# A change to a kernel

A Trainium2 kernel in raw Bass. Each change is traced through the code before it is run; then its result is given, and at the end why.

## The inputs

From the reference program:

~~~python
kernel_name = 'mk_cond_resid_d2_seqx_r4_1578d0'
~~~

The reference program's inputs, by name, type and shape:

~~~text
x: float32 [8, 256, 1024]
condB_coeff: float32 [8]
itok_B_0_23: int32 [8]
mask_Bx4096x4096_ik1: int32 [8, 1024, 1024]
L0_cond_W: float32 [1024, 1024]
L0_cond_b: float32 [1024]
L1_cond_W: float32 [1024, 1024]
L1_cond_b: float32 [1024]
L1_cond_lora_As: float32 [32, 1024, 16]
L1_cond_lora_Bs: float32 [32, 16, 1024]
~~~

## The kernel

This version passes the check below. Parts that the changes do not touch are left out, as marked.

~~~python
from contextlib import ExitStack
import concourse.bass as bass
from concourse import mybir
ALU = mybir.AluOpType
ACT = mybir.ActivationFunctionType
F32 = mybir.dt.float32
F32R = mybir.dt.float32r
I32 = mybir.dt.int32
P = 128
BANK = 512
RING = 6
SCALING = 2.0
def cond_residual_two_layers(nc, x, cols, slot_ids, mask, w0, w1, b1, lora_a, lora_b, out):
    NB, XG, _, PAIR, T = x.shape
    KT = XG * PAIR
    D = KT * P
    SLOTS, _, _, R = lora_a.shape
    ST = T // P
    HALF = D // 2
    HT = KT // 2
    HALVED = 4
    FIRST = 2
    B_HI, B_ALL = 6 * R, 7 * R
    assert PAIR * T == BANK == HALF and PAIR == 2 and ST == 2 and XG == 4 and R == 16
    assert HT < RING < KT and FIRST == 2 and NB > FIRST + 1
    Y11, Y21, Y12, Y22 = range(4)
    S1, S4, V12, S3, S2 = 1, 2, 4, 5, 6
    Y_ORDER = (Y11, S3, V12, Y22, S1, S2, S4)
    W11, W12, W21, W22, T1, T2, T4 = range(7)
    T3 = W12
    T_SUMS = [(T1, k) for k in range(HT)] + [(T3, 0), (T2, 0), (T3, 1), (T2, 1), (T4, 0), (T4, 1)]
    T_ORDER = [(t, c) for t in (T1, T3, T4, T2) for c in range(2)]
    with ExitStack() as ctx:
        def sb(name, shape, dt):
            return ctx.enter_context(nc.sbuf_tensor(name, shape, dt))
        def sem(name):
            return ctx.enter_context(nc.semaphore(name))
        ident = sb("ident", [P, P], F32)
        cols_all = sb("cols_all", [P, NB + KT], F32)
        coeff_all, b0_cols = cols_all[:, 0:NB], cols_all[:, NB:NB + KT]
        coeff_two = sb("coeff_two", [P, NB], F32)
        coeff_neg = sb("coeff_neg", [P, NB], F32)
        ids = sb("ids", [1, NB], I32)
        a_raw = sb("a_raw", [P, KT + HT, R], F32)
        a_parts = sb("a_parts", [P, KT + HT, 2, R], F32R)
        h_stack = sb("h_stack", [P, T], F32R)
        b_tmp = sb("b_tmp", [P, HALF], F32R)
        w1_at = nc.sbuf_top - 2 * 7 * HT * HALF * 4
        w1_size = 7 * HT * HALF * 4
        w1_raw = [nc.alloc_sbuf_tensor_at(f"w1_raw{n}", [P, 7, HT, HALF], F32, offset=w1_at + n * w1_size) for n in range(2)]
        w1_two = [nc.alloc_sbuf_tensor_at(f"w1_two{n}", [P, 7, HT, HALF], F32R, offset=w1_at + n * w1_size) for n in range(2)]
        ring_at = w1_at - 2 * RING * D * 4
        ring_raw = nc.alloc_sbuf_tensor_at("ring_raw", [P, 2, RING, D], F32, offset=ring_at)
        ring = nc.alloc_sbuf_tensor_at("ring", [P, 2, RING, D], F32R, offset=ring_at)
        wc_hi, wc_lo = ring[:, 0], ring[:, 1]
        w0_at, sums, mask_at = ring_raw[:, 0], ring_raw[:, 1], ring_raw[:, 1].bitcast(I32)
        x_at = ring_at - KT * 2 * T * 4
        x_both = nc.alloc_sbuf_tensor_at("x_both", [P, XG, 2, PAIR, T], F32, offset=x_at)
        x_two = nc.alloc_sbuf_tensor_at("x_two", [P, XG, 2, PAIR, T], F32R, offset=x_at)
        x_raw = x_both[:, :, 1]
        y_at = x_at - 7 * HT * 2 * P * 4
        y_raw = nc.alloc_sbuf_tensor_at("y_raw", [P, 7, HT, 2, P], F32, offset=y_at)
        y_two = nc.alloc_sbuf_tensor_at("y_two", [P, 7, HT, 2, P], F32R, offset=y_at)
        b_at = y_at - D * 4
        b_raw = nc.alloc_sbuf_tensor_at("b_raw", [P, D], F32, offset=b_at)
        b_stack = nc.alloc_sbuf_tensor_at("b_stack", [P, D], F32R, offset=b_at)
        z_at = b_at - ST * D * 4
        z_rows = nc.alloc_sbuf_tensor_at("z_rows", [P, ST, D], F32, offset=z_at)
        b1_raw = nc.alloc_sbuf_tensor_at("b1_raw", [KT, P], F32, offset=z_at)
        b1_parts = nc.alloc_sbuf_tensor_at("b1_parts", [KT, 2, P], F32R, offset=z_at + P * 4)
        fill_ones = nc.alloc_sbuf_tensor_at("fill_ones", [P, T], F32, offset=z_at + BANK * 4)
        fill_zeros = nc.alloc_sbuf_tensor_at("fill_zeros", [P, D], F32, offset=z_at + D * 4)
        assert nc.sbuf_base <= z_at, (nc.sbuf_base, z_at)
        banks = [ctx.enter_context(nc.psum_tensor(f"bank{j}", [P, BANK], F32)) for j in range(8)]
        SETS = ((5, 6, 7, 0), (1, 2, 3, 4))
        cols_in = sem("cols_in")
        ids_in = sem("ids_in")
        b1_in = sem("b1_in")
        w0_first = [sem(f"w0_first{u}") for u in range(HALVED)]
        mask_first = [sem(f"mask_first{u}") for u in range(HALVED)]
        x_in = [sem(f"x_in{g}") for g in range(XG)]
        w0_in = [sem(f"w0_in{j}") for j in range(RING)]
        ring_in = [sem(f"ring_in{j}") for j in range(RING)]
        w1_in = [sem(f"w1_in{k}") for k in range(KT)]
        w22_in = [sem(f"w22_in{c}") for c in range(2)]
        w21_in = [sem(f"w21_in{c}") for c in range(2)]
        a_in = sem("a_in")
        b_in = sem("b_in")
        z_out = [sem(f"z_out{s}") for s in range(ST)]
        ident_zero = sem("ident_zero")
        ident_done = sem("ident_done")
        coeff_done = sem("coeff_done")
        fill_done = sem("fill_done")
        stacks_set = sem("stacks_set")
        w0_diag = sem("w0_diag")
        w1_diag = sem("w1_diag")
        t_diag = sem("t_diag")
        b1_hi_done = sem("b1_hi_done")
        b1_lo_done = sem("b1_lo_done")
        b1_done = sem("b1_done")
        a_diff_done = sem("a_diff_done")
        a_hi_done = sem("a_hi_done")
        a_lo_done = sem("a_lo_done")
        b_hi_done = sem("b_hi_done")
        b_tmp_done = sem("b_tmp_done")
        b_lo_done = sem("b_lo_done")
        w1_hi_done = sem("w1_hi_done")
        w1_lo_done = sem("w1_lo_done")
        w12_copied = sem("w12_copied")
        t_sum_done = sem("t_sum_done")
        t_hi_done = sem("t_hi_done")
        t_lo_done = sem("t_lo_done")
        x_hi_done = sem("x_hi_done")
        x_lo_done = sem("x_lo_done")
        sum_done = sem("sum_done")
        wc_hi_done = sem("wc_hi_done")
        wc_lo_done = sem("wc_lo_done")
        block_used = sem("block_used")
        y_full = sem("y_full")
        y_copied = sem("y_copied")
        y_sum_done = sem("y_sum_done")
        s_done = sem("s_done")
        y_hi_done = sem("y_hi_done")
        y_lo_done = sem("y_lo_done")
        h_full = sem("h_full")
        h_hi_done = sem("h_hi_done")
        h_lo_done = sem("h_lo_done")
        w12_read = sem("w12_read")
        p_full = sem("p_full")
        p_copied = sem("p_copied")
        p_added = sem("p_added")
        z_full = sem("z_full")
        z_done = sem("z_done")
        z_added = sem("z_added")
        out_v = out.rearrange("b (s p) n -> b s p n", p=P)
        w1_u = w1.rearrange("k p o -> p k o")
        def pair(b, u):
            return (u + PAIR) % XG if b == 0 and u < HT else u % HT
        def slot(buf, e):
            return buf[:, e % RING, :].rearrange("p (k o) -> p k o", k=PAIR)
        def entry(b, k):
            return KT * b + k
        def has_diagonal(b, k):
            return pair(b, k) // PAIR == k // HT
        def diagonals(b, k, h=1):
            if b == 0 and k < HALVED:
                return PAIR * (k - PAIR) + h + 1
            return PAIR + HT * b + (k + 1 if k < PAIR else k + 1 - HT)
        def need(eng, s, n):
            if n > 0:
                eng.wait_ge(s, n)
        def mask_landed(eng, e):
            eng.wait_ge(ring_in[e % RING], 16 * (e // RING + 1))
        def w0_landed(eng, e):
            eng.wait_ge(w0_in[e % RING], 16 * (e // RING + 1))
        def parts(b, k, h=1):
            return 2 * k + h + 1 if b == 0 and k < HALVED else KT * b + k + HALVED + 1
        def first_bank(o):
            return banks[SETS[1][o % HT]][:, 0:T]
        def layer0_bank(b, o):
            return banks[SETS[(b + o // HT) % 2][o % HT]]
        def layer1_bank(b, i):
            return banks[SETS[b % 2][i]]
        def h_bank(b):
            return banks[SETS[1][3] if b == 0 else SETS[(b + 1) % 2][0]]
        def by_rows(ap):
            return ap.rearrange("p (s t) -> p s t", s=ST)
        def y_count(b, o):
            return KT * b + o + 1
        def block_read(eng, b, k):
            if k < 0:
                b, k = b - 1, k + KT
            if k % HT == HT - 1:
                eng.wait_ge(y_full, y_count(b, k))
            else:
                eng.wait_ge(block_used, (KT - 2) * b + (k + 1 if k < HT else k))
        def winograd(b):
            return b >= FIRST
        def y_rows(o):
            return slice(Y11, Y21 + 1) if o < HT else slice(Y12, Y22 + 1)
        def y_parts(b, n):
            if winograd(b):
                return KT + XG * (FIRST - 1) + len(Y_ORDER) * (b - FIRST) + Y_ORDER.index(n) + 1
            return n + 1 if b == 0 else KT + XG * (b - 1) + n // PAIR + 1
        def s_count(b, n):
            return 4 * (b - FIRST) + (S3, S1, S2, S4).index(n) + 1
        def t_sums(t, i):
            return T_SUMS.index((t, i)) + 1
        def t_count(t, c):
            return T_ORDER.index((t, c)) + 1
        def t_raw(t):
            return w1_raw[0][:, T4] if t == T3 else w1_raw[1][:, t]
        def z_rows_of(b, i):
            return ((1, 1), (1, 0), (0, 0), (0, 1))[i] if winograd(b) else (i // 2, i % 2)
        def z_piece(b, i):
            s, n = z_rows_of(b, i)
            return z_rows[:, s, n * HALF:(n + 1) * HALF]
        def z_place(b, i):
            return (2, 1, 0, 3).index(i) + 1 if winograd(b) else i + 1
        def z_read(eng, b, i):
            if winograd(b):
                eng.wait_ge(z_added, 4 * (b - FIRST) + z_place(b, i))
            else:
                eng.wait_ge(z_done, 4 * b + z_place(b, i))
        X, V, W, Y = range(4)
        block = ctx.enter_context(nc.Block())
        @block.sync
        def _(sp):
            def load_weights(b, k):
                e = entry(b, k)
                if e >= RING:
                    block_read(sp, b, k - RING)
                j, h = pair(b, k), k // HT
                if b == 0 and k < HALVED:
                    for i in range(PAIR):
                        w0_s = w0_first[k] if i == 0 else w0_in[e % RING]
                        mask_s = mask_first[k] if i == 0 else ring_in[e % RING]
                        sp.dma_start(slot(w0_at, e)[:, i, :], w0[j, h][:, i, :]).then_inc(w0_s, 16)
                        if k > 0 or i > 0:
                            sp.dma_start(slot(mask_at, e)[:, i, :], mask[0, j, h][:, i, :]).then_inc(mask_s, 16)
                else:
                    sp.dma_start(w0_at[:, e % RING, :], w0[j, h].rearrange("p k o -> p (k o)")).then_inc(w0_in[e % RING], 16)
                    sp.dma_start(mask_at[:, e % RING, :], mask[b, j, h].rearrange("p k o -> p (k o)")).then_inc(ring_in[e % RING], 16)
            def load_w1(k):
                j = PAIR * (k // HT)
                sp.dma_start(w1_raw[1][:, j:j + PAIR, k % HT, :],
                             w1[k].rearrange("p (n o) -> p n o", n=PAIR)).then_inc(w1_in[k], 16)
            def load_quarter(t, c, n, s):
                sp.dma_start(w1_raw[1][:, t, PAIR * c:PAIR * (c + 1), :],
                             w1_u[:, HT + PAIR * c:HT + PAIR * (c + 1), n * HALF:(n + 1) * HALF]).then_inc(s, 16)
            def load_x(b, g):
                if b > 0:
                    block_read(sp, b - 1, KT - 1)
                sp.dma_start(x_raw[:, g], x[b, g]).then_inc(x_in[g], 16)
            def load_lora(b):
                slot = sp.value_load(ids[0:1, b:b + 1], min_val=0, max_val=SLOTS - 1)
                need(sp, a_lo_done, b)
                sp.dma_start(a_raw[:, 0:KT, :],
                             lora_a[bass.ds(slot, 1)].rearrange("a p k r -> (a p) k r")).then_inc(a_in, 16)
                if b == 0:
                    sp.wait_ge(stacks_set, 2)
                need(sp, z_full, 4 * b)
                sp.dma_start(b_raw[0:B_ALL, :], lora_b[bass.ds(slot, 1)].rearrange("a r o -> (a r) o")).then_inc(b_in, 16)
            for u in range(HT):
                load_x(0, pair(0, u))
                load_weights(0, u)
            for k in range(HT):
                load_w1(k)
            for u in range(HT, KT):
                load_weights(0, u)
            sp.wait_ge(ids_in, 16)
            load_lora(0)
            for k in range(HT, KT):
                load_w1(k)
            for b in range(1, NB):
                for u in range(PAIR):
                    load_weights(b, u)
                for g in range(XG):
                    load_x(b, g)
                for u in range(PAIR, RING):
                    load_weights(b, u)
                if b >= FIRST:
                    load_lora(b)
                if b < FIRST:
                    for c in range(2):
                        load_quarter(T2, c, 1, w22_in[c])
                for u in range(RING, KT):
                    load_weights(b, u)
                if b < FIRST:
                    load_lora(b)
                    for c in range(2):
                        load_quarter(T4, c, 0, w21_in[c])
        @block.gpsimd
        def _(pool):
            pool.memset(ident[:], 0.0).then_inc(ident_zero, 1)
            pool.wait_ge(ident_zero, 1)
            pool.affine_select(ident[:], ident[:], compare_op=ALU.not_equal, fill=1.0, base=0,
                               pattern=[[-1, P]], channel_multiplier=1).then_inc(ident_done, 1)
            pool.wait_ge(ident_done, 1)
            pool.wait_ge(cols_in, 16)
            pool.tensor_scalar(coeff_two[:], coeff_all, 2.0, None, ALU.mult).then_inc(coeff_done, 1)
            pool.tensor_scalar(coeff_neg[:], coeff_all, -1.0, None, ALU.mult).then_inc(coeff_done, 1)
            def w0_diagonal(b, k):
                e = entry(b, k)
                for i in range(PAIR):
                    if b == 0 and k < HALVED and i == 0:
                        pool.wait_ge(w0_first[k], 16)
                    else:
                        w0_landed(pool, e)
                    at = (PAIR * pair(b, k) + i) % HT * P
                    blk = slot(w0_at, e)[:, i, at:at + P]
                    ins = pool.tensor_tensor(blk, blk, ident[:], ALU.add)
                    if b == 0 and k < HALVED or i == PAIR - 1:
                        ins.then_inc(w0_diag, 1)
            def w1_diagonal(k):
                pool.wait_ge(w1_in[k], 16)
                blk = w1_raw[1][:, W11 if k < HT else W22, k % HT, (k % HT) * P:(k % HT + 1) * P]
                pool.tensor_tensor(blk, blk, ident[:], ALU.add).then_inc(w1_diag, 1)
            def lora_a_diff(b):
                pool.wait_ge(a_in, 16 * (b + 1))
                need(pool, a_lo_done, b)
                pool.tensor_tensor(a_raw[:, KT:KT + HT, :], a_raw[:, HT:KT, :], a_raw[:, 0:HT, :],
                                   ALU.subtract).then_inc(a_diff_done, 1)
            def lora_a_low(b):
                pool.wait_ge(a_hi_done, b + 1)
                pool.tensor_tensor(a_parts[:, :, 1, :], a_raw[:], a_parts[:, :, 0, :].bitcast(F32),
                                   ALU.subtract).then_inc(a_lo_done, 1)
            def lora_b_low(b, n):
                if n == 0:
                    pool.wait_ge(a_lo_done, b + 1)
                pool.wait_ge(b_tmp_done, 2 * b + n + 1)
                cols = slice(n * HALF, (n + 1) * HALF)
                pool.tensor_tensor(b_stack[B_HI:B_ALL, cols], b_raw[B_HI:B_ALL, cols],
                                   b_tmp[B_HI:B_ALL, :].bitcast(F32), ALU.subtract).then_inc(b_lo_done, 1)
            w0_diagonal(0, PAIR)
            w0_diagonal(0, PAIR + 1)
            for k in range(HT):
                w1_diagonal(k)
            pool.wait_ge(w1_diag, HT)
            pool.wait_ge(b1_in, 16)
            pool.tensor_copy(b1_parts[:, 0, :], b1_raw[:]).then_inc(b1_hi_done, 1)
            pool.wait_ge(b1_hi_done, 1)
            pool.tensor_tensor(b1_parts[:, 1, :], b1_raw[:], b1_parts[:, 0, :].bitcast(F32),
                               ALU.subtract).then_inc(b1_lo_done, 1)
            pool.wait_ge(stacks_set, 2)
            pool.dma_start(b_stack[B_ALL:B_ALL + 1, :], b1_parts[:, 0, :]).then_inc(b1_done, 16)
            pool.wait_ge(b1_lo_done, 1)
            pool.dma_start(b_stack[B_ALL + 1:B_ALL + 2, :], b1_parts[:, 1, :]).then_inc(b1_done, 16)
            w0_diagonal(0, KT - 2)
            w0_diagonal(0, KT - 1)
            lora_a_diff(0)
            for k in range(HT, KT):
                w1_diagonal(k)
            lora_a_low(0)
            lora_b_low(0, 0)
            pool.wait_ge(b_lo_done, 1)
            w0_diagonal(1, 0)
            w0_diagonal(1, 1)
            pool.wait_ge(w0_diag, diagonals(1, 1))
            lora_b_low(0, 1)
            for b in range(1, NB):
                pool.wait_ge(b_lo_done, 2 * b)
                w0_diagonal(b, KT - 2)
                w0_diagonal(b, KT - 1)
                if b + 1 < NB:
                    w0_diagonal(b + 1, 0)
                    w0_diagonal(b + 1, 1)
                lora_a_diff(b)
                lora_a_low(b)
                lora_b_low(b, 0)
                lora_b_low(b, 1)
        @block.tensor
        def _(pe):
            def warm_up(n):
                for _ in range(n):
                    pe.transpose(banks[SETS[0][0]][:, 0:P], ident[:], ident[:])
            def first_high(u, i, o):
                w = slot(wc_hi, entry(0, u))[:, i, (o % HT) * P:(o % HT + 1) * P]
                for n in range(2):
                    pe.matmul(first_bank(o), w, x_two[:, pair(0, u), n, i, :], start=(u % HT == 0 and i == 0 and n == 0), stop=False,
                              skip_group_check=True)
            def first_low(u, i, o):
                last = u % HT == HT - 1 and i == PAIR - 1
                w = slot(wc_lo, entry(0, u))[:, i, (o % HT) * P:(o % HT + 1) * P]
                ins = pe.matmul(first_bank(o), w, x_two[:, pair(0, u), 0, i, :], start=False, stop=last, skip_group_check=True)
                if last:
                    ins.then_inc(y_full, 1)
                return ins
            def layer0_first(h):
                outs = range(HT * h, HT * (h + 1))
                if h == 1:
                    pe.wait_ge(y_lo_done, y_parts(0, HT - 1))
                for u in outs:
                    pe.wait_ge(x_lo_done, u % HT + 1)
                    for n, blocks in enumerate([[i] for i in range(PAIR)] if u < HALVED or u % HT == HT - 1 else [range(PAIR)]):
                        pe.wait_ge(wc_hi_done, parts(0, u, n) if u < HALVED else parts(0, u))
                        for part in [[o] for o in outs] if u % HT == HT - 1 and blocks[0] == PAIR - 1 else [outs]:
                            for i in blocks:
                                for o in part:
                                    first_high(u, i, o)
                            pe.wait_ge(wc_lo_done, parts(0, u, n) if u < HALVED else parts(0, u))
                            for i in blocks:
                                for o in part:
                                    ins = first_low(u, i, o)
                    if u % HT < HT - 1:
                        ins.then_inc(block_used, 1)
            def bank_free(b, o):
                i = o % HT
                if o >= HT:
                    z_read(pe, b - 1, i)
                elif b == 1:
                    pe.wait_ge(y_lo_done, y_parts(0, HT + i))
                    if i == 3:
                        pe.wait_ge(h_lo_done, 1)
                else:
                    pe.wait_ge(y_sum_done, KT * (b - 2) + HT + i + 1)
                    if i == 0:
                        pe.wait_ge(h_lo_done, b)
            def unit_high(b, u, k, o):
                if k == 0:
                    bank_free(b, o)
                w = slot(wc_hi, entry(b, u))[:, k % PAIR, (o % HT) * P:(o % HT + 1) * P]
                pe.matmul(layer0_bank(b, o)[:, 0:2 * T], w, x_two[:, k // PAIR, :, k % PAIR, :], start=(k == 0), stop=False,
                          skip_group_check=True)
            def unit_low(b, u, k, o):
                w = slot(wc_lo, entry(b, u))[:, k % PAIR, (o % HT) * P:(o % HT + 1) * P]
                ins = pe.matmul(layer0_bank(b, o)[:, 0:T], w, x_two[:, k // PAIR, 0, k % PAIR, :], start=False, stop=(k == KT - 1),
                                skip_group_check=True)
                if k == KT - 1:
                    ins.then_inc(y_full, 1)
                return ins
            def layer0_units(b, units):
                h = units[0] // HT
                outs = range(HT * h, HT * (h + 1))
                for u in units:
                    pe.wait_ge(x_lo_done, XG * b + u % HT + 1)
                    pe.wait_ge(wc_hi_done, parts(b, u))
                    for k in range(PAIR * (u % HT), PAIR * (u % HT + 1)):
                        for o in outs:
                            unit_high(b, u, k, o)
                for u in units:
                    pe.wait_ge(wc_lo_done, parts(b, u))
                    ks = range(PAIR * (u % HT), PAIR * (u % HT + 1))
                    if u % HT < HT - 1:
                        for k in ks:
                            for o in outs:
                                ins = unit_low(b, u, k, o)
                        ins.then_inc(block_used, 1)
                    else:
                        for o in outs:
                            for k in ks:
                                unit_low(b, u, k, o)
            def layer0_half(b, h):
                if b > FIRST:
                    for u in range(HT * h, HT * (h + 1), PAIR):
                        layer0_units(b, (u, u + 1))
                    return
                for u in range(HT * h, HT * (h + 1)):
                    pe.wait_ge(x_lo_done, XG * b + u % HT + 1)
                    pe.wait_ge(wc_hi_done, parts(b, u))
                    for k in range(PAIR * (u % HT), PAIR * (u % HT + 1)):
                        outs = range(HT * h, HT * (h + 1))
                        for part in [[o] for o in outs] if k == KT - 1 else [outs]:
                            for o in part:
                                unit_high(b, u, k, o)
                            pe.wait_ge(wc_lo_done, parts(b, u))
                            for o in part:
                                ins = unit_low(b, u, k, o)
                    if u % HT < HT - 1:
                        ins.then_inc(block_used, 1)
            def product(bank, q, j, k, start):
                for n, (yp, wp) in enumerate(((0, 0), (0, 1), (1, 0))):
                    ins = pe.matmul(bank[:], y_two[:, q, k, yp, :], w1_two[wp][:, j, k, :],
                                    start=(start and k == 0 and n == 0), stop=False, skip_group_check=True)
                return ins
            def plain(b, i, k):
                s, n = z_rows_of(b, i)
                j = k // HT
                return product(layer1_bank(b, i), 2 * j + s, PAIR * j + n, k % HT, j == 0)
            def low_rank(hs, q, a, k, start):
                return pe.matmul(hs, a_parts[:, a, :, :], y_two[:, q, k, :, :], start=start, stop=False,
                                 skip_group_check=True)
            def plain_low_rank(b):
                pe.wait_ge(a_lo_done, b + 1)
                for k in range(KT):
                    ins = low_rank(h_bank(b)[0:2 * R, :], y_rows(k), k, k % HT, k == 0)
                ins.then_inc(h_full, 1)
            def winograd_low_rank(b):
                pe.wait_ge(a_lo_done, b + 1)
                hs = h_bank(b)[0:2 * R, :]
                for k in range(HT):
                    low_rank(hs, slice(Y11, S1 + 1), k, k, k == 0)
                for k in range(HT):
                    low_rank(hs[:, 0:2 * P], V12, HT + k, k, False)
                for k in range(HT):
                    ins = low_rank(hs[:, 2 * P:4 * P], Y22, KT + k, k, False)
                ins.then_inc(h_full, 1)
            def close(b, i):
                pe.wait_ge(h_hi_done, 3 * (b + 1))
                pe.wait_ge(h_lo_done, b + 1)
                pe.wait_ge(b_hi_done, b + 1)
                pe.wait_ge(b_lo_done, 2 * (b + 1))
                if b == 0:
                    pe.wait_ge(b1_done, 32)
                s, n = z_rows_of(b, i)
                pe.matmul(layer1_bank(b, i)[:], h_stack[:, s * P:(s + 1) * P], b_stack[:, n * HALF:(n + 1) * HALF],
                          start=False, stop=True, skip_group_check=True).then_inc(z_full, 1)
            def all_banks(k, yp, wp):
                h = k // HT
                for i in range(4):
                    s, half = z_rows_of(0, i)
                    pe.matmul(layer1_bank(0, i)[:], y_two[:, PAIR * h + s, k % HT, yp, :],
                              w1_two[wp][:, PAIR * h + half, k % HT, :], start=(k == 0 and yp == wp), stop=False,
                              skip_group_check=True)
            def low_weights(k):
                pe.wait_ge(w1_lo_done, k + 1)
                all_banks(k, 0, 1)
            def layer1_first(h):
                if h == 1:
                    low_weights(HT - 1)
                for k in range(HT * h, HT * (h + 1)):
                    if k == KT - 1:
                        pe.wait_ge(y_lo_done, y_parts(0, k))
                        plain_low_rank(0)
                    pe.wait_ge(w1_hi_done, k + 1)
                    pe.wait_ge(y_hi_done, y_parts(0, k))
                    all_banks(k, 0, 0)
                    pe.wait_ge(y_lo_done, y_parts(0, k))
                    all_banks(k, 1, 0)
                    if k != HT - 1:
                        low_weights(k)
            def layer1_plain(b):
                for k in range(0, HT, PAIR):
                    pe.wait_ge(y_lo_done, y_parts(b, k))
                    for i in range(4):
                        pe.wait_ge(y_sum_done, KT * (b - 1) + i + 1)
                        plain(b, i, k)
                        ins = plain(b, i, k + 1)
                if b == FIRST - 1:
                    ins.then_inc(w12_read, 1)
                pe.wait_ge(y_lo_done, y_parts(b, KT - 1))
                plain_low_rank(b)
                for i in range(4):
                    for k in range(HT, KT):
                        plain(b, i, k)
                    if i > 0:
                        close(b, i - 1)
                close(b, 3)
            def layer1_winograd(b):
                def whole(i, q, j, start):
                    pe.wait_ge(y_lo_done, y_parts(b, q))
                    if j in (T1, T2, T3, T4):
                        pe.wait_ge(t_lo_done, t_count(j, 1))
                    for k in range(HT):
                        ins = product(layer1_bank(b, i), q, j, k, start)
                    return ins
                copied = 3 * (b - FIRST)
                pe.wait_ge(y_sum_done, KT * (b - 1) + HT)
                whole(X, Y11, W11, True).then_inc(p_full, 1)
                whole(V, S3, T3, True).then_inc(p_full, 1)
                whole(W, V12, W21, True)
                pe.wait_ge(p_copied, copied + 2)
                whole(V, Y22, T4, False)
                pe.wait_ge(y_lo_done, y_parts(b, S1))
                pe.wait_ge(y_sum_done, KT * (b - 1) + HT + 1)
                winograd_low_rank(b)
                whole(Y, S1, T1, True).then_inc(p_full, 1)
                pe.wait_ge(p_copied, copied + 1)
                whole(X, S2, T2, False).then_inc(p_full, 1)
                close(b, W)
                close(b, V)
                pe.wait_ge(y_lo_done, y_parts(b, S4))
                pe.wait_ge(p_added, b - FIRST + 1)
                for k in range(HT):
                    product(layer1_bank(b, Y), S4, W22, k, False)
                    if k == PAIR - 1:
                        pe.wait_ge(p_copied, copied + 3)
                        close(b, X)
                close(b, Y)
            pe.wait_ge(ident_done, 1)
            warm_up(30)
            for h in range(2):
                layer0_first(h)
                layer1_first(h)
            for i in range(4):
                close(0, i)
            for b in range(1, NB):
                layer0_half(b, 0)
                layer0_half(b, 1)
                if winograd(b):
                    layer1_winograd(b)
                else:
                    layer1_plain(b)
        @block.scalar
        def _(act):
            def weights_high(b, k):
                e = entry(b, k)
                for lo, hi in ((0, HALF), (HALF, D)) if b == 0 and k < HALVED else ((0, D),):
                    act.wait_ge(sum_done, parts(b, k, lo // HALF))
                    act.activation(wc_hi[:, e % RING, lo:hi], sums[:, e % RING, lo:hi], ACT.Identity,
                                   bias=coeff_neg[:, b:b + 1]).then_inc(wc_hi_done, 1)
            def w1_high(k):
                act.wait_ge(w1_in[k], 16)
                act.wait_ge(w1_diag, k + 1)
                j = PAIR * (k // HT)
                act.activation(w1_two[0][:, j:j + PAIR, k % HT, :], w1_raw[1][:, j:j + PAIR, k % HT, :],
                               ACT.Copy).then_inc(w1_hi_done, 1)
            def w12_copy(k):
                act.wait_ge(w1_in[k], 16)
                act.activation(t_raw(T3)[:, k, :], w1_raw[1][:, W12, k, :], ACT.Copy).then_inc(w12_copied, 1)
            def t_high(t, c):
                act.wait_ge(t_sum_done, t_sums(t, PAIR * c + 1 if t == T1 else c))
                if t == T3:
                    act.wait_ge(w12_read, 1)
                elif t == T4:
                    act.wait_ge(t_lo_done, t_count(T3, c))
                ks = slice(PAIR * c, PAIR * (c + 1))
                act.activation(w1_two[0][:, t, ks, :], t_raw(t)[:, ks, :], ACT.Copy).then_inc(t_hi_done, 1)
            def x_high(b, g):
                g = pair(b, g)
                act.wait_ge(x_in[g], 16 * (b + 1))
                act.activation(x_two[:, g, 0], x_raw[:, g], ACT.Copy).then_inc(x_hi_done, 1)
            def y_high_first(o):
                act.wait_ge(y_full, o + 1)
                act.activation(y_two[:, y_rows(o), o % HT, 0, :], by_rows(first_bank(o)), ACT.Identity,
                               bias=b0_cols[:, o:o + 1]).then_inc(y_hi_done, 1)
            def y_copy(b, o):
                act.wait_ge(y_full, y_count(b, o))
                act.activation(y_raw[:, y_rows(o), o % HT, 1, :], by_rows(layer0_bank(b, o)[:, T:2 * T]), ACT.Identity,
                               bias=b0_cols[:, o:o + 1]).then_inc(y_copied, 1)
            def y_high_pair(b, g):
                act.wait_ge(y_sum_done, KT * (b - 1) + PAIR * (g + 1))
                o = PAIR * g
                ks = slice(o % HT, o % HT + PAIR)
                act.activation(y_two[:, y_rows(o), ks, 0, :], y_raw[:, y_rows(o), ks, 1, :],
                               ACT.Copy).then_inc(y_hi_done, 1)
            def y_high(b, n):
                if n in (Y11, V12, Y22):
                    act.wait_ge(y_sum_done, KT * (b - 1) + (HT if n == Y11 else KT))
                else:
                    act.wait_ge(s_done, s_count(b, n))
                at = S4 if n == V12 else S2 if n == S3 else n
                act.activation(y_two[:, n, :, 0, :], y_raw[:, at, :, 1, :], ACT.Copy).then_inc(y_hi_done, 1)
            def h_high(b):
                act.wait_ge(h_full, b + 1)
                hs = h_bank(b)[:].rearrange("p (s n t) -> p n s t", s=ST, n=2)
                for lo, hi, n in ((0, 2 * R, 0), (2 * R, 4 * R, 1), (B_HI, B_ALL, 0)):
                    act.activation(by_rows(h_stack[lo:hi, :]), hs[0:hi - lo, n], ACT.Copy,
                                   scale=SCALING).then_inc(h_hi_done, 1)
            def p_copy(b, n):
                i, to = ((X, W), (V, X), (X, Y))[n]
                act.wait_ge(p_full, 4 * (b - FIRST) + (1, 2, 4)[n])
                s, _ = z_rows_of(b, to)
                act.wait_ge(z_out[s], 16 * b)
                act.activation(z_piece(b, to), layer1_bank(b, i)[:], ACT.Copy).then_inc(p_copied, 1)
            def z_copy(b, i):
                act.wait_ge(z_full, 4 * b + z_place(b, i))
                s, _ = z_rows_of(b, i)
                need(act, z_out[s], 16 * b)
                act.activation(z_piece(b, i), layer1_bank(b, i)[:], ACT.Copy).then_inc(z_done, 1)
            def store(b, s, lo=0, hi=D):
                for i in range(4):
                    rows, n = z_rows_of(b, i)
                    if rows == s and lo <= n * HALF < hi:
                        z_read(act, b, i)
                act.dma_start(out_v[b, s][:, lo:hi], z_rows[:, s, lo:hi]).then_inc(z_out[s], 16)
            def lora_a_high(b):
                act.wait_ge(a_diff_done, b + 1)
                need(act, h_full, b)
                act.activation(a_parts[:, :, 0, :], a_raw[:], ACT.Copy).then_inc(a_hi_done, 1)
            def lora_b_high(b):
                act.wait_ge(b_in, 16 * (b + 1))
                act.activation(b_stack[0:B_HI, :], b_raw[0:B_HI, :], ACT.Copy).then_inc(b_hi_done, 1)
            def lora_b_copy(b, n):
                need(act, b_lo_done, 2 * b + n)
                act.activation(b_tmp[B_HI:B_ALL, :], b_raw[B_HI:B_ALL, n * HALF:(n + 1) * HALF],
                               ACT.Copy).then_inc(b_tmp_done, 1)
            act.dma_start(cols_all[:], cols).then_inc(cols_in, 16)
            act.dma_start(slot(mask_at, 0)[:, 0, :], mask[0, pair(0, 0), 0][:, 0, :]).then_inc(mask_first[0], 16)
            x_high(0, 0)
            act.wait_ge(fill_done, 2)
# ... lines 662 to 729 left out
            weights_high(2, 3)
            for g in range(XG):
                x_high(2, g)
            t_high(T3, 0)
# ... lines 734 to 818 left out
        def _(dve):
# ... lines 820 to 835 left out
            def weights_low(b, k, h=None):
                lo, hi = (0, D) if h is None else (HALF * h, HALF * (h + 1))
                n = parts(b, k) if h is None else parts(b, k, h)
                dve.wait_ge(wc_hi_done, n)
                dve.wait_ge(sum_done, n)
                e = entry(b, k)
                dve.scalar_tensor_tensor(out=wc_lo[:, e % RING, lo:hi], in0=sums[:, e % RING, lo:hi],
                                         scalar=coeff_neg[:, b:b + 1], in1=wc_hi[:, e % RING, lo:hi].bitcast(F32),
                                         op0=ALU.add, op1=ALU.subtract).then_inc(wc_lo_done, 1)
            def step(b, k):
                if k < KT - 1:
                    weights_sum(b, k + 1)
                weights_low(b, k)
            def w1_low(k):
                dve.wait_ge(w1_hi_done, k + 1)
                if k < HT:
                    dve.wait_ge(t_sum_done, t_sums(T1, k))
                    dve.wait_ge(w12_copied, k + 1)
                j = PAIR * (k // HT)
                dve.tensor_tensor(w1_two[1][:, j:j + PAIR, k % HT, :], w1_raw[1][:, j:j + PAIR, k % HT, :],
                                  w1_two[0][:, j:j + PAIR, k % HT, :].bitcast(F32),
                                  ALU.subtract).then_inc(w1_lo_done, 1)
            def w22_diagonal(c):
                dve.wait_ge(w22_in[c], 16)
                for k in range(PAIR * c, PAIR * (c + 1)):
                    blk = t_raw(T2)[:, k, k * P:(k + 1) * P]
                    ins = dve.tensor_tensor(blk, blk, ident[:], ALU.add)
                ins.then_inc(t_diag, 1)
            def t1_sum(k):
                dve.wait_ge(w1_in[k], 16)
                dve.wait_ge(w1_diag, k + 1)
                dve.tensor_tensor(t_raw(T1)[:, k, :], w1_raw[1][:, W12, k, :], w1_raw[1][:, W11, k, :],
                                  ALU.subtract).then_inc(t_sum_done, 1)
# ... lines 869 to 882 left out
            def t_low(t, c):
                ks = slice(PAIR * c, PAIR * (c + 1))
                dve.wait_ge(t_hi_done, t_count(t, c))
                dve.tensor_tensor(w1_two[1][:, t, ks, :], t_raw(t)[:, ks, :],
                                  w1_two[0][:, t, ks, :].bitcast(F32), ALU.subtract).then_inc(t_lo_done, 1)
            def x_low(b, g):
                dve.wait_ge(x_hi_done, XG * b + g + 1)
                g = pair(b, g)
                dve.tensor_tensor(x_two[:, g, 1], x_raw[:, g], x_two[:, g, 0].bitcast(F32), ALU.subtract).then_inc(x_lo_done, 1)
            def y_low_first(o):
                dve.wait_ge(y_hi_done, o + 1)
                dve.scalar_tensor_tensor(out=y_two[:, y_rows(o), o % HT, 1, :], in0=by_rows(first_bank(o)),
                                         scalar=b0_cols[:, o:o + 1], in1=y_two[:, y_rows(o), o % HT, 0, :].bitcast(F32),
                                         op0=ALU.add, op1=ALU.subtract).then_inc(y_lo_done, 1)
            def y_sum(b, o):
                dve.wait_ge(y_copied, KT * (b - 1) + o + 1)
                ys = y_raw[:, y_rows(o), o % HT, 1, :]
                dve.tensor_tensor(ys, by_rows(layer0_bank(b, o)[:, 0:T]), ys, ALU.add).then_inc(y_sum_done, 1)
            def y_low_pair(b, g):
                dve.wait_ge(y_hi_done, y_parts(b, PAIR * g))
                o = PAIR * g
                ks = slice(o % HT, o % HT + PAIR)
                dve.tensor_tensor(y_two[:, y_rows(o), ks, 1, :], y_raw[:, y_rows(o), ks, 1, :],
                                  y_two[:, y_rows(o), ks, 0, :].bitcast(F32), ALU.subtract).then_inc(y_lo_done, 1)
            def y_add(b, n):
                def at(q):
                    return y_raw[:, q, :, 1, :]
# ... lines 910 to 924 left out
            def y_low(b, n):
                dve.wait_ge(y_hi_done, y_parts(b, n))
                at = S4 if n == V12 else S2 if n == S3 else n
                dve.tensor_tensor(y_two[:, n, :, 1, :], y_raw[:, at, :, 1, :],
                                  y_two[:, n, :, 0, :].bitcast(F32), ALU.subtract).then_inc(y_lo_done, 1)
            def h_low(b):
                dve.wait_ge(h_hi_done, 3 * (b + 1))
                hs = h_bank(b)[:].rearrange("p (s n t) -> p n s t", s=ST, n=2)
                dve.scalar_tensor_tensor(out=by_rows(h_stack[4 * R:6 * R, :]), in0=hs[0:2 * R, 0], scalar=SCALING,
                                         in1=by_rows(h_stack[0:2 * R, :]).bitcast(F32),
                                         op0=ALU.mult, op1=ALU.subtract).then_inc(h_lo_done, 1)
            def p_add(b):
                dve.wait_ge(p_full, 4 * (b - FIRST) + 3)
                dve.wait_ge(p_copied, 3 * (b - FIRST) + 2)
                to = z_piece(b, X)
                dve.tensor_tensor(to, layer1_bank(b, Y)[:], to, ALU.add).then_inc(p_added, 1)
            def z_add(b, i):
                dve.wait_ge(z_full, 4 * b + z_place(b, i))
                if i == X:
                    dve.wait_ge(p_added, b - FIRST + 1)
                else:
                    dve.wait_ge(p_copied, 3 * (b - FIRST) + (1 if i == W else 3))
                if i == V:
                    dve.wait_ge(z_out[1], 16 * b)
                of = z_piece(b, Y if i == V else i)
                dve.tensor_tensor(z_piece(b, i), layer1_bank(b, i)[:], of, ALU.add).then_inc(z_added, 1)
# ... lines 951 to 1031 left out
            t_low(T1, 1)
            for g in range(XG):
                x_low(2, g)
            weights_low(2, 3)
# ... lines 1036 to 1119 left out
def kernel(x, condB_coeff, itok_B_0_23, mask_Bx4096x4096_ik1, L0_cond_W, L0_cond_b, L1_cond_W, L1_cond_b,
# ... lines 1121 to 1123 left out
    from concourse.bass_utils import run_bass_kernel_spmd
    nc = bacc.Bacc("TRN2", target_bir_lowering=False, num_devices=1, dynamic_dma_scratch_size=1024)
    x, w0, w1, la = (np.asarray(a) for a in (x, L0_cond_W, L1_cond_W, L1_cond_lora_As))
    NB, T, D = x.shape
    KT = D // P
    given = {"x": x.reshape(NB, T, KT // 2, 2, P).transpose(0, 2, 4, 3, 1),
# ... lines 1130 to 1133 left out
             "lora_a": la.reshape(la.shape[0], KT, P, la.shape[2]).transpose(0, 2, 1, 3), "lora_b": np.tile(np.asarray(L1_cond_lora_Bs), (1, 7, 1))}
    arrays, args = {}, []
    for name, a in given.items():
        a = np.ascontiguousarray(a)
        arrays[f"in_{name}"] = a
        args.append(nc.dram_tensor(f"in_{name}", a.shape, mybir.dt.from_np(a.dtype), kind="ExternalInput").ap())
    args.append(nc.dram_tensor("out", (NB, T, D), F32, kind="ExternalOutput").ap())
# ... lines 1141 to 1144 left out
~~~

## The check

Each version is built for the chip and then run in the instruction-level simulator with its race detector on. The run must end, and the outputs must be finite and agree with the reference within bounds. A version can fail by a data race, a semaphore race, a deadlock, NaN or inf, wrong values, a read of memory that it has not written, or a refusal by the build. The simulator fills memory that was never written with NaN and refuses most reads of bytes that still belong to an earlier tile.

## Change 1, to the kernel above

~~~diff
--- before.py
+++ after.py
@@ -135,7 +135,7 @@
         out_v = out.rearrange("b (s p) n -> b s p n", p=P)
         w1_u = w1.rearrange("k p o -> p k o")
         def pair(b, u):
-            return (u + PAIR) % XG if b == 0 and u < HT else u % HT
+            return (u + PAIR) % XG if (u < HT if b == 0 else u >= HT) else u % HT
         def slot(buf, e):
             return buf[:, e % RING, :].rearrange("p (k o) -> p k o", k=PAIR)
         def entry(b, k):
@@ -145,7 +145,7 @@
         def diagonals(b, k, h=1):
             if b == 0 and k < HALVED:
                 return PAIR * (k - PAIR) + h + 1
-            return PAIR + HT * b + (k + 1 if k < PAIR else k + 1 - HT)
+            return PAIR + HT * b + (k + 1 if k < PAIR else k + 1 - (HT if b == 0 else PAIR))
         def need(eng, s, n):
             if n > 0:
                 eng.wait_ge(s, n)
@@ -340,8 +340,8 @@
             lora_b_low(0, 1)
             for b in range(1, NB):
                 pool.wait_ge(b_lo_done, 2 * b)
-                w0_diagonal(b, KT - 2)
-                w0_diagonal(b, KT - 1)
+                w0_diagonal(b, HT)
+                w0_diagonal(b, HT + 1)
                 if b + 1 < NB:
                     w0_diagonal(b + 1, 0)
                     w0_diagonal(b + 1, 1)
@@ -400,11 +400,11 @@
                 if k == 0:
                     bank_free(b, o)
                 w = slot(wc_hi, entry(b, u))[:, k % PAIR, (o % HT) * P:(o % HT + 1) * P]
-                pe.matmul(layer0_bank(b, o)[:, 0:2 * T], w, x_two[:, k // PAIR, :, k % PAIR, :], start=(k == 0), stop=False,
+                pe.matmul(layer0_bank(b, o)[:, 0:2 * T], w, x_two[:, pair(b, u), :, k % PAIR, :], start=(k == 0), stop=False,
                           skip_group_check=True)
             def unit_low(b, u, k, o):
                 w = slot(wc_lo, entry(b, u))[:, k % PAIR, (o % HT) * P:(o % HT + 1) * P]
-                ins = pe.matmul(layer0_bank(b, o)[:, 0:T], w, x_two[:, k // PAIR, 0, k % PAIR, :], start=False, stop=(k == KT - 1),
+                ins = pe.matmul(layer0_bank(b, o)[:, 0:T], w, x_two[:, pair(b, u), 0, k % PAIR, :], start=False, stop=(k == KT - 1),
                                 skip_group_check=True)
                 if k == KT - 1:
                     ins.then_inc(y_full, 1)
@@ -432,8 +432,9 @@
                                 unit_low(b, u, k, o)
             def layer0_half(b, h):
                 if b > FIRST:
-                    for u in range(HT * h, HT * (h + 1), PAIR):
-                        layer0_units(b, (u, u + 1))
+                    n = HT if h == 1 else PAIR
+                    for u in range(HT * h, HT * (h + 1), n):
+                        layer0_units(b, range(u, u + n))
                     return
                 for u in range(HT * h, HT * (h + 1)):
                     pe.wait_ge(x_lo_done, XG * b + u % HT + 1)
~~~

### Trace

1. The hunks, in order.
   - `pair(b, u)`: for b > 0 and u >= 4 the group becomes `(u + 2) % 4`. This touches w0 and mask load indices, x indices and `has_diagonal`.
   - `diagonals`: for b > 0 and k >= 2 it subtracts 2 instead of 4. This is the wait value on `w0_diag`.
   - Pool loop: diagonals are added to entries (b,4),(b,5) instead of (b,6),(b,7).
   - `unit_high`/`unit_low`: the x group is `pair(b, u)` instead of `k // PAIR`.
   - `layer0_half`: for b > 2 the second half issues one group of four units, passed as a range.

2. `pair` by hand. b = 0: u = 0..3 gives 2,3,0,1 and u = 4..7 gives 0,1,2,3, both as before. b = 1: u = 0..3 gives 0,1,2,3 and u = 4..7 gives 2,3,0,1. Each half still covers every group once. `load_weights` uses the same j for `w0[j, h]` and `mask[b, j, h]`, so the two operands of one slot stay matched. `x_high` and `x_low` call `pair(b, g)` only with g < 4, which for b > 0 is the identity, so `x_in[g]` and the x buffers keep their groups.

3. Does PE pair the right x with the right weights? For b = 1, u = 4, k runs over 0,1. The weights are `slot(wc_hi, entry(1,4))[:, k % PAIR]`, loaded from group 2, contraction blocks 4 and 5. The x operand is `x_two[:, 2, :, k % PAIR, :]`, the same blocks. At u = 7, k = 6,7, the weights and x are both group 1. For u < 4, `pair(b,u)` equals the old `k // PAIR`. `unit_high` and `unit_low` are reached only with b >= 1, since batch 0 uses `first_high`/`first_low`. The sum over groups is merely reordered.

4. Is x group 2 ready at u = 4, where the wait is only `x_lo_done >= XG*b + 1`? `layer0_half(b, 0)` ran before on the same queue and passed the wait for u = 3, `XG*b + 4`. All four groups were written before any second-half matmul. The later overwrite in `load_x(b+1, g)` waits for `block_read(b, 7)`, which is `y_full >= 8(b+1)`, after the last read of every group. This closes.

5. Diagonals. `has_diagonal(b,k)` is `pair // 2 == k // 4`. For b > 0 it is true at k = 0,1 and now k = 4,5 (pairs 2,3). For b = 0 it stays 2,3,6,7. Pool writes columns `(PAIR*pair + i) % HT * P`: (b,4) gives blocks 0,1 and (b,5) gives 2,3. With input blocks 4,5,6,7 in the upper half, those are outputs 4..7, so the identity lands on the true diagonal.

6. Counts of `w0_diag`. Batch 0: (0,2),(0,3) increment four times, matching 1..4; (0,6),(0,7) bring 5,6, and `2 + 0 + k + 1 - 4` gives 5,6. Batch 1: (1,0),(1,1) bring 7,8; (1,4),(1,5) bring 9,10, and `2 + 4 + k + 1 - 2` gives 9,10. Batch 2: (2,0),(2,1) bring 11,12 in Pool's order, and the formula gives 11,12. The last batch skips the b+1 pair and ends on its own fourth. The consumer, `weights_sum`, is left out; its diagonal wait is not visible.

7. Pool's landed waits. Entry (1,4) is e = 12, slot 0, `w0_in[0] >= 48`. The third load of that slot supplies it. The next load into slot 0 is e = 18, gated by `block_read(1, 4)`, hence behind PE's read of that entry. No other load's increments can meet the value of 48.

8. PE grouping for b = 3, h = 1: n = 4, one call with `range(4, 8)`; `units[0] // HT` works on a range. Highs: u = 4..7, k = 0..7, `start` only at k = 0 per bank, over columns 0:512 of each bank. Lows follow with start False into columns 0:256. The bits set by the highs make these accumulate, as the Trainium skill's PSUM page states. No second start falls into a bank in between. For u = 7 the low k = 7 of each output increments `y_full`, after all lows of 4..6, since matmuls complete in program order per the TensorE page. First half: n = 2, calls (0,1),(2,3), as before.

9. `block_used` counts. Units 4,5,6 each increment once, after their lows, so a batch still gives six, `KT - 2`. `block_read(b,4)` waits for `6b + 4`: three from the first half plus unit 4. The values remain those of the right unit.

10. Does holding four units deadlock a ring of six? PE needs (b,4)..(b,7) high before releasing (b,4). Loading (b,6) needs (b,0) used and (b,7) needs (b,1) used, both released by the first pair of half 0. The two other slots take (b+1,0) after (b,2) and (b+1,1) after `y_full` of (b,3), both already given. Entry (b+1,2) waits for (b,4), and SP issued (b,7) long before it. `load_lora(b)` between (b,5) and (b,6) waits for `z_full` of b-1, and PE finished layer 1 of b-1 before this half. The low parts are made from sums and highs, with no PE wait in `weights_low`. No printed cycle appears.

11. Does moving the diagonal to (b,4) create a new cycle? `w0_diagonal(b, 4)` stands behind `pool.wait_ge(b_lo_done, 2*b)`, so the sum of (b,4) needs `lora_b_low(b-1, 1)`, hence ACT's `lora_b_copy(b-1, 1)` and `a_hi_done`. Formerly only the sum of (b,6) did. If DVE takes the sum of (b,4) before something ACT needs ahead of that copy, a cycle would form. The data side allows the copy early: lora rows of b-1 are issued by SP before batch b's weights, and (b,4) cannot load until (b-1,6) is released. The ACT and DVE call orders are mostly left out, so this stays a residual risk, not a finding.

12. Pool's neighbours. (b,4),(b,5) land before (b,6),(b,7) did, and the following (b+1,0) waits for (b,2) used, unchanged. `lora_a_diff(b)` is not delayed by the move. Both diagonal adds of an entry write disjoint 128-column blocks and the second carries the increment, as in other entries of the same shape.

13. Weighing. Indices, diagonal columns, semaphore counts, PSUM accumulation and ring depth all agree in the printed lines. The riskiest new access is the read of x group 2 at u = 4, closed by the earlier wait `XG*b + 4`. The remaining doubt is the earlier dependence of sum (b,4) on the preceding lora work, where the engine orders are hidden. The forecast is a pass, with a deadlock as the leading alternative.

Verdict before the run: it passes the check (chance of passing: 77 in 100).

### Result

The version passed the check.

## Why change 1 passed

A near version failed with a data race:

~~~text
RaceCondition: Single-core race (core 0)
READ(ring_raw_53) without proper synchronization with prior op WRITE(ring_raw_53) which is Pool instruction #33, but this READ is only synchronized with Pool instructions through #28.
Prior Instruction I-563 :  PL TensorTensor wait:S[w0_in2]>=32 out=[dt.float32@ring_raw_53_set+2048:[[12288, 128], [1, 128]]] in=[dt.float32@ring_raw_53_set+2048:[[12288, 128], [1, 128]], dt.float32@ident_set:[[128, 128], [1, 128]]] op=AluOpType.add 
[cut]
~~~

From that version to this one:

~~~diff
--- before.py
+++ after.py
@@ -146,7 +146,5 @@
             if b == 0 and k < HALVED:
                 return PAIR * (k - PAIR) + h + 1
-            if b == 0:
-                return k + 1 - PAIR
-            return HT * b + (k + 1 if k < PAIR else k + 1 - PAIR)
+            return PAIR + HT * b + (k + 1 if k < PAIR else k + 1 - (HT if b == 0 else PAIR))
         def need(eng, s, n):
             if n > 0:
@@ -435,6 +433,7 @@
             def layer0_half(b, h):
                 if b > FIRST:
-                    for u in range(HT * h, HT * (h + 1), PAIR):
-                        layer0_units(b, (u, u + 1))
+                    n = HT if h == 1 else PAIR
+                    for u in range(HT * h, HT * (h + 1), n):
+                        layer0_units(b, range(u, u + n))
                     return
                 for u in range(HT * h, HT * (h + 1)):
~~~

The easiest place to break was the wait value for the identity add. The rule comes from the code and the race message: a reader that relies on its `w0_diag` wait must wait for at least the running count of `w0_diag` increments that includes its own block.

Batch 0 gives six increments: four from entries (0,2) and (0,3), which increment per half, and two from (0,6) and (0,7). Entry (1,0) is therefore seventh. The line `return PAIR + HT * b + (k + 1 if k < PAIR else k + 1 - (HT if b == 0 else PAIR))` gives 2 + 4 + 1 = 7, then 8, then 9 and 10 for (1,4) and (1,5).

The near version returned `HT * b + (k + 1 ...)`, which is 5 for (1,0), a count already reached with (0,6). Its message names the Pool add I-563, with wait `w0_in2>=32` and offset 2048. That is slot 2, second load, entry 8, first block of (1,0). The reader is likely `weights_sum`, whose lines are left out. It could start before that add.

The moved Pool calls `w0_diagonal(b, HT)` and `w0_diagonal(b, HT + 1)` match `has_diagonal`, true at k = 4 and 5 for b > 0. The four-unit PE grouping is in this version and not in the near one, and this version passed.

On a chip. No chip run of this version is shown, and a pass in the simulator leaves that open.

The trace in hindsight. The forecast was right. Step 6 decided it: the counts 5,6, then 7,8, then 9,10 and 11,12 recount correctly. The near version also gave 5,6 for (0,6) and (0,7), but from (1,0) on its values were too low by two. Step 11 has one false phrase, "Formerly only the sum of (b,6) did": (b,7) and, through the same Pool loop, (b+1,0) and (b+1,1) stood behind that wait too. Step 6's consumer, step 10's cycle check and step 11's engine order rested partly on left-out lines. The result settles step 11's open doubt: no deadlock arose in the simulated run. It also shows no race at the unseen wait in `weights_sum`.

To carry over. When a change moves which ring entries get an extra in-place producer step, recount that producer's semaphore from the first increment, including a first batch that increments per half, and compare each wait value with its own block's place.
